# A change to a kernel

A Trainium2 kernel in raw Bass. Each change is traced through the code before it is run; then its result is given, and at the end why.

## The inputs

From the reference program:

~~~python
kernel_name = 'mk_gnn_ffn_d2_gnn_r32_5b02e3'
~~~

The reference program's inputs, by name, type and shape:

~~~text
x: float32 [96, 1024]
src: int32 [3072]
dst: int32 [3072]
edge_type_5: int32 [3072]
L0_gnn_edge_type_weights: float32 [4]
L0_gnn_wq: float32 [1024, 1024]
L0_gnn_bq: float32 [1024]
L0_gnn_wk: float32 [1024, 1024]
L0_gnn_bk: float32 [1024]
L0_gnn_wv: float32 [1024, 1024]
L0_gnn_bv: float32 [1024]
L0_gnn_wiq: float32 [1024, 1024]
L0_gnn_biq: float32 [1024]
L0_gnn_wik: float32 [1024, 1024]
L0_gnn_bik: float32 [1024]
L0_gnn_wiv: float32 [1024, 1024]
L0_gnn_biv: float32 [1024]
L0_gnn_wo: float32 [1024, 1024]
L0_gnn_bo: float32 [1024]
L0_ffn_centroid: float32 [8, 1024]
L0_ffn_Wg: float32 [8, 1024, 2736]
L0_ffn_bg: float32 [8, 2736]
L0_ffn_W1: float32 [8, 1024, 2736]
L0_ffn_b1: float32 [8, 2736]
L0_ffn_W2: float32 [8, 2736, 1024]
L0_ffn_b2: float32 [8, 1024]
L1_gnn_W: float32 [1024, 1024]
L1_gnn_b: float32 [1024]
L1_ffn_rhs: float32 [1024, 1024]
~~~

## The kernel

This version passes the check below. Parts that the changes do not touch are left out, as marked.

~~~python
import numpy as np
import concourse.bass as bass
from concourse import mybir
from contextlib import ExitStack
def gnn_moe_gcn_int8_kernel(nc, x_in, src_in, dst_in, etype_in, etw_in,
                            wq, bq, wk, bk, wv, bv, wiq, biq, wik, bik, wiv, biv, wo, bo,
                            centroid, Wg, bg, W1, b1, W2, b2, gcn_w, gcn_b, rhs_in, out):
    F32, BF16, I32 = mybir.dt.float32, mybir.dt.bfloat16, mybir.dt.int32
    ALU, ACT, AX = mybir.AluOpType, mybir.ActivationFunctionType, mybir.AxisListType
    P = 128
    N, D = x_in.shape
    KD = D // P
    HALF = D // 2
    HC = HALF // P
    NE, _, FF = Wg.shape
    FC = -(-FF // P)
    CW = [min(P, FF - P * c) for c in range(FC)]
    EDGES = src_in.shape[0]
    EC = EDGES // P
    DH = 64
    HEADS = D // DH
    NTYPES = etw_in.shape[0]
    LN_EPS, NEG, INT8_MAX = 1e-5, -1e30, 127.0
# ... lines 24 to 34 stand in the diff
        return 2 if kind == DOWN and group_width(g) % P else 1
    def slot_parts(s):
        return sum(parts(g, k) for g in range(len(GROUPS)) for k in range(3) if slot_of(g, k) == s)
    def slot_parts_until(g, kind):
        return sum(parts(h, kind) for h in range(g + 1) if slot_of(h, kind) == slot_of(g, kind))
# ... lines 40 to 64 stand in the diff
    def taken(i):
        who = TGROUPS[i][1]
        return who, sum(w == who for _, w in TGROUPS[:i + 1])
    VECTORS = [bq, biq, bk, bik, bv, biv]
    C_BG = len(VECTORS) * KD
    C_B1 = C_BG + NE * FC
    C_CEN = C_B1 + NE * FC
    NCOLS = C_CEN + KD * NE
    ctx = ExitStack()
    with ctx:
        def sb(name, shape, dt=F32):
            return ctx.enter_context(nc.sbuf_tensor(name, shape, dt))
# ... lines 77 to 84 stand in the diff
        we_b = sb("we_b", [P, NE, N])
        silu = sb("silu", [P, 2, N])
        hid = sb("hid", [P, 2, N])
        hT = sb("hT", [P, 2, N])
        ident = sb("ident", [P, P])
# ... lines 90 to 92 left out
        dinv = sb("dinv", [N, 1])
        ones = sb("ones", [P, P])
        stats = sb("stats", [N, 12])
# ... lines 96 to 167 stand in the diff
        gate_bank, up_bank, acc_bank = tbank[0:2], tbank[2:4], obank
        s_const = sem("s_const")
        s_rows0 = sem("s_rows0")
        s_x = sem("s_x")
# ... lines 172 to 178 stand in the diff
        s_ta = sem("s_ta")
        s_o = sem("s_o")
        s_od = sem("s_od")
        s_s = sem("s_s")
        s_sd = sem("s_sd")
# ... lines 184 to 188 left out
        s_ln = sem("s_ln")
        s_erow = sem("s_erow")
# ... lines 191 to 204 left out
        s_init = sem("s_init")
# ... lines 206 to 216 left out
        s_rq = sem("s_rq")
# ... lines 218 to 220 left out
        s_res = sem("s_res")
        s_out = sem("s_out")
        block = ctx.enter_context(nc.Block())
# ... lines 224 to 245 stand in the diff
                    s = slot_of(g, kind)
                    release(e, g, kind)
                    sp.dma_start(ring[:, s, 0:KD * w].rearrange("p (k w) -> p k w", w=w),
                                 src[e, :, c0:c0 + w].rearrange("(k p) w -> p k w", p=P)).then_inc(s_full[s], 16)
# ... lines 250 to 252 left out
                dst = ring[:, s, :].rearrange("p (c d) -> p c d", d=D)
                sp.dma_start(dst[:, 0:whole, :], W2[e, c0:c0 + whole * P, :].rearrange("(c p) d -> p c d", p=P)
                             ).then_inc(s_full[s], 16)
# ... lines 256 to 273 stand in the diff
            sp.wait_ge(s_out, 32)
        @block.gpsimd
        def _(pool):
# ... lines 277 to 281 left out
            nc.gpsimd.memset(bg_rows, 0.0).then_inc(s_rows0, 1)
            nc.gpsimd.memset(b1_rows, 0.0).then_inc(s_rows0, 1)
# ... lines 284 to 288 left out
            nc.gpsimd.memset(ones[:, :], 1.0).then_inc(s_const, 1)
# ... lines 290 to 301 left out
            wait_taken(pool, ("edges", 0))
# ... lines 303 to 305 left out
            last.then_inc(s_1h, 1)
            pool.wait_ge(s_cval, 1)
            for c in range(EC):
# ... lines 309 to 329 stand in the diff
            for k, (v, t) in enumerate(((src_in, 0), (dst_in, 1), (etype_in, 2))):
# ... lines 331 to 337 stand in the diff
                act.dma_start(rows[FC - 1:FC, :, 0:CW[-1]], v[:, (FC - 1) * P:FF].rearrange("e (c j) -> c e j", c=1)
                              ).then_inc(s_rows, 16)
            act.dma_start(cen, centroid).then_inc(s_rows, 16)
            act.dma_start(etw, etw_in.partition_broadcast(N)).then_inc(s_small, 16)
            act.dma_start(b2_sb, b2).then_inc(s_small, 16)
            act.dma_start(bo_row, bo.partition_broadcast(1)).then_inc(s_small, 16)
            def deviation(n):
                act.wait_ge(s_var, n + 1)
                nc.scalar.activation(dev[:, :], mv[:, 2:3], ACT.Sqrt).then_inc(s_dev, 1)
            def take(name, dst, src):
                i = TINDEX[name]
                act.wait_ge(s_t, i + 1)
                nc.scalar.copy(dst, src).then_inc(s_ta, 1)
            def take_weights(m, hf):
# ... lines 352 to 374 stand in the diff
                    take(name, PT[:, 4 * j:4 * j + 4, :],
                         tbank[TINDEX[name] % TB][0:N, 0:4 * N].rearrange("p (h n) -> p h n", n=N))
            deviation(1)
            act.wait_ge(s_ln, 2)
            nc.scalar.activation(v2, ln, ACT.Square, accum_out=sc[:, 0:1]).then_inc(s_xsq, 1)
            name = ("x1", 1)
            take(name, aT[:, HC:KD, :], tbank[TINDEX[name] % TB][:, 0:HC * N].rearrange("p (k n) -> p k n", n=N))
            act.wait_ge(s_gd, 1)
# ... lines 383 to 394 stand in the diff
                    w = CW[c]
                    act.wait_ge(s_gate, e * FC + c + 1)
                    act.wait_ge(s_ufree, e * FC + c + 1)
                    nc.scalar.activation(silu[0:w, c % 2, :], gate_bank[c % 2][0:w, 0:N], ACT.Silu,
                                         bias=cols[0:w, bass.ds(e * FC + (C_BG + c), 1)]).then_inc(s_gfree, 1)
# ... lines 400 to 411 left out
        def _(dve):
            chain = [0]
            def link(ins):
# ... lines 415 to 449 stand in the diff
            wait_taken(dve, ("edges", 0))
            link(nc.vector.tensor_scalar(code[:, 0, :], eT[:, 2, :], 0.0, float(NTYPES), ALU.is_equal, ALU.mult))
            link(nc.vector.tensor_tensor(code[:, 0, :], code[:, 0, :], eT[:, 2, :], ALU.add))
# ... lines 453 to 455 left out
            def later_same_edge(j):
                dve.wait_ge(s_s, S_KEY + j + 1)
                if j:
                    dve.wait_ge(s_sd, S_KEY + j)
# ... lines 460 to 463 left out
                last.then_inc(s_sd, 1)
            def last_edges(j):
                dve.wait_ge(s_s, S_CODE + j + 1)
                nc.vector.reduce_max(best[:, j, :], sbank[(S_CODE + j) % 2][0:N, 0:4 * N]
                                     .rearrange("p (c m) -> p m c", m=N), AX.X).then_inc(s_sd, 1)
# ... lines 469 to 496 left out
            def softmax_a():
                dve.wait_ge(s_sd, S_SC + 4)
                link(nc.vector.reduce_max(mx[:, 0, :], S, AX.X))
                nc.vector.tensor_tensor(S, S, heads(mx[:, 0, :]), ALU.subtract).then_inc(s_sub, 1)
            def softmax_b():
# ... lines 502 to 504 left out
                nc.vector.tensor_tensor(S, S, heads(mx[:, 2, :]), ALU.mult).then_inc(s_prob, 1)
            def side_work(f):
                if f < 3:
                    later_same_edge(2 * f)
                    later_same_edge(2 * f + 1)
                if f == 2:
                    dve.wait_ge(s_sd, S_KEY + 6)
                    nc.vector.scalar_tensor_tensor(code[:, 1, :], dup, 0.0, code[:, 0, :], ALU.is_equal,
                                                   ALU.mult).then_inc(s_cval, 1)
                if f == 3:
                    adjacency()
                if 4 <= f < 7:
                    last_edges(2 * (f - 4))
                    last_edges(2 * (f - 4) + 1)
                if f == 6:
                    mask_values()
                if f == 7:
# ... lines 522 to 543 stand in the diff
                if taken(TINDEX[name])[0] == "v":
                    take(name, PT[:, 4 * j:4 * j + 4, :], chunks(tbank[TINDEX[name] % TB][0:N, 0:4 * N]))
            for hf in range(2):
                j = S_PV + hf
                dve.wait_ge(s_s, j + 1)
                nc.vector.tensor_tensor(outT[:, hf * HC:(hf + 1) * HC, :], chunks(sbank[j % 2][:, 0:HC * N]),
                                        cols[:, LIV * KD + hf * HC:LIV * KD + (hf + 1) * HC]
                                        .rearrange("p (k n) -> p k n", n=1).to_broadcast([P, HC, N]),
                                        ALU.add).then_inc(s_sd, 1)
            for hf in range(2):
                xs = x[:, hf * HALF:(hf + 1) * HALF]
                dve.wait_ge(s_o, 2 * LO + hf + 1)
                nc.vector.tensor_tensor(xs, xs, obank[hf][0:N, :], ALU.add).then_inc(s_od, 1)
            dve.wait_ge(s_od, 2 * LO + 2)
# ... lines 558 to 580 left out
            nc.vector.tensor_scalar(dist[:, 7, :], dist[:, 6, :], sc[:, 4:5], None, ALU.mult).then_inc(s_we, 1)
            take(("we", 0), weT, tbank[TINDEX[("we", 0)] % TB][0:NE, 0:N])
            for hf in range(2):
                j = S_WE + hf
                dve.wait_ge(s_s, j + 1)
                nc.vector.tensor_copy(we_b[:, hf * 4:hf * 4 + 4, :], chunks(sbank[j % 2][:, 0:4 * N])
                                      ).then_inc(s_sd, 1)
# ... lines 588 to 599 stand in the diff
                    dve.wait_ge(s_up, e * FC + c + 1)
                    dve.wait_ge(s_gfree, e * FC + c + 3)
                    nc.vector.scalar_tensor_tensor(hid[0:w, c % 2, :], up_bank[c % 2][0:w, 0:N],
                                                   cols[0:w, bass.ds(e * FC + (C_B1 + c), 1)], silu[0:w, c % 2, :],
                                                   ALU.add, ALU.mult).then_inc(s_ufree, 1)
                    dve.wait_ge(s_ufree, e * FC + c + 3)
# ... lines 606 to 615 stand in the diff
                        dve.wait_ge(s_rscale, e + 1)
                        nc.vector.reciprocal(rinv[:, 0, :], rmax).then_inc(s_rinv, 1)
                        nc.vector.tensor_copy(rscale[:, bass.ts(e, P)], rmax)
            dve.wait_ge(s_hfree, CHUNKS + 2)
            nc.vector.tensor_copy(yT[:, 0:HC, :], chunks(acc_bank[0][:, 0:HC * N])).then_inc(s_y, 1)
            for hf in range(2):
# ... lines 622 to 624 left out
                nc.vector.tensor_tensor(xs, xs, sbank[j % 2][0:N, :], ALU.add).then_inc(s_sd, 1)
            dve.wait_ge(s_sd, S_Y + 2)
# ... lines 627 to 629 left out
            nc.vector.tensor_copy(zT[:, 0:HC, :], chunks(sbank[j % 2][:, 0:HC * N])).then_inc(s_sd, 1)
            dve.wait_ge(s_z, 1)
            dve.wait_ge(s_s, S_ROW + 1)
            nc.vector.tensor_copy(row_sum, sbank[S_ROW % 2][0:1, 0:N]).then_inc(s_sd, 1)
# ... lines 634 to 646 left out
            nc.vector.tensor_scalar(qb, qf, ROUND, None, ALU.subtract).then_inc(s_q, 1)
            name = ("q", 0)
            take(name, qT[:, 0:HC, :], chunks(tbank[TINDEX[name] % TB][:, :].bitcast(BF16)[:, 0:HC * N]))
            for hf in range(2):
                cut = slice(hf * HALF, (hf + 1) * HALF)
                dve.wait_ge(s_o, O_INT8 + hf + 1)
                link(nc.vector.scalar_tensor_tensor(res[:, cut], obank[hf][0:N, :], sc[:, 6:7], rscale[0:N, cut],
                                                    ALU.mult, ALU.mult))
                nc.vector.tensor_tensor(res[:, cut], res[:, cut], x[:, cut], ALU.add).then_inc(s_res, 1)
        @block.tensor
        def _(pe):
            def open_bank(name):
                i = TINDEX[name]
                if i >= TB:
                    who, n = taken(i - TB)
# ... lines 662 to 670 stand in the diff
                        last = nc.tensor.transpose(b[:, c * P:(c + 1) * P],
                                                   ring[:, s, c * D + k * P:c * D + (k + 1) * P], ident[:, :])
                    last.then_inc(s_t, 1)
            def transpose_rows(name, src):
                for hf in range(2):
                    b = open_bank((name, hf))
                    for c in range(HC):
                        k = hf * HC + c
                        last = nc.tensor.transpose(b[:, c * N:(c + 1) * N], src[:, k * P:(k + 1) * P],
                                                   ident[0:N, 0:N])
                    last.then_inc(s_t, 1)
            def side(j):
                if j >= 2:
                    pe.wait_ge(s_sd, j - 1)
                return sbank[j % 2]
            def product(j):
                if j >= 2:
                    pe.wait_ge(s_od, j - 1)
# ... lines 689 to 708 stand in the diff
                for e in range(NE):
                    nc.tensor.transpose(b[:, first + e * FC:first + (e + 1) * FC], rows[:, e, :], ident[0:FC, 0:FC])
            for k in range(KD):
# ... lines 712 to 724 stand in the diff
                b = side(S_KEY + j)
                for c in range(4):
# ... lines 727 to 743 left out
            def scores(r):
                for par in range(2):
                    b = side(S_SC + 2 * r + par)
                    rows = slice(DH * par, DH * (par + 1))
# ... lines 748 to 751 left out
            def side_work(f):
                if f < 3:
                    spread_keys(2 * f)
                    spread_keys(2 * f + 1)
                if f == 3:
                    pe.wait_ge(s_1h, 1)
                    count_edges()
                if f == 4:
                    pe.wait_ge(s_dcode, 1)
                if 4 <= f < 7:
                    spread_codes(2 * (f - 4))
                    spread_codes(2 * (f - 4) + 1)
                if f == 7:
                    pe.wait_ge(s_od, 2 * LIK + 2)
# ... lines 766 to 788 stand in the diff
                for i in range(4):
                    last = nc.tensor.transpose(b[0:N, i * N:(i + 1) * N], S[:, 4 * j + i, :], ident[0:N, 0:N])
                last.then_inc(s_t, 1)
# ... lines 792 to 799 left out
            pe.wait_ge(s_sd, S_PV + 2)
            for k in (KD - 2, KD - 1):
# ... lines 802 to 808 stand in the diff
            pe.wait_ge(s_csq, 1)
            b = side(S_DIST)
# ... lines 811 to 813 left out
            nc.tensor.matmul(b[0:N, 0:NE], spread(csq[:, 0:1], N), ident[0:NE, 0:NE], start=False, stop=True).then_inc(s_s, 1)
            pe.wait_ge(s_we, 1)
            b = open_bank(("we", 0))
            nc.tensor.transpose(b[0:NE, 0:N], dist[:, 7, :], ident[0:N, 0:N]).then_inc(s_t, 1)
# ... lines 818 to 823 left out
            for hf in range(2):
                pe.wait_ge(s_od, O_GCN)
                b = acc_bank[hf]
                for c in range(HC):
                    k = hf * HC + c
# ... lines 829 to 843 stand in the diff
                off = (c - GROUPS[g][0]) * P
                gw = group_width(g)
                for kind, b, s_done, s_free in ((GATE, gate_bank[c % 2], s_gate, s_gfree),
                                                (UP, up_bank[c % 2], s_up, s_ufree)):
                    if c == GROUPS[g][0]:
                        wait_loaded(e, g, kind)
                    pe.wait_ge(s_free, e * FC + c + 1)
# ... lines 851 to 855 left out
            def contract(e, c):
                g, w = group_of[c], CW[c]
                if c == GROUPS[g][0]:
                    wait_loaded(e, g, DOWN)
                pe.wait_ge(s_h, e * FC + c + 1)
# ... lines 861 to 879 left out
            pe.wait_ge(s_ln, 3)
            for hf in range(2):
# ... lines 882 to 884 left out
                    last = nc.tensor.matmul(b[:, c * N:(c + 1) * N], ln_t[:, k * P:(k + 1) * P], adjT[:, :],
                                            start=True, stop=True)
                last.then_inc(s_s, 1)
            nc.tensor.matmul(side(S_ROW)[0:1, 0:N], ones[0:N, 0:1], adjT[:, :], start=True, stop=True).then_inc(s_s, 1)
# ... lines 889 to 895 stand in the diff
                for c in range(HC):
                    k = hf * HC + c
                    last = nc.tensor.transpose(b[:, c * N:(c + 1) * N], qb[:, k * P:(k + 1) * P], ident_b[0:N, 0:N])
                last.then_inc(s_t, 1)
            wait_x_stage(pe, "q")
            pe.wait_ge(s_rq, 4 * NE)
            for hf in range(2):
# ... lines 903 to 906 left out
                last.then_inc(s_o, 1)
# ... lines 908 to 912 left out
def kernel(**inputs):
# ... lines 914 to 919 left out
    for name in _INS:
        a = _np.ascontiguousarray(inputs[name])
        arrays[f"in_{name}_dram"] = a
        args.append(nc.dram_tensor(f"in_{name}_dram", a.shape, _mybir.dt.from_np(a.dtype), kind="ExternalInput").ap())
    for i, (shape, dtype) in enumerate(_OUTS):
        dt = _mybir.dt.from_np(_np.dtype(dtype))
        args.append(nc.dram_tensor(f"out_{i}_dram", shape, dt, kind="ExternalOutput").ap())
# ... lines 927 to 930 left out
~~~

## The check

Each version is built for the chip and then run in the instruction-level simulator with its race detector on. The run must end, and the outputs must be finite and agree with the reference within bounds. A version can fail by a data race, a semaphore race, a deadlock, NaN or inf, wrong values, a read of memory that it has not written, or a refusal by the build. The simulator fills memory that was never written with NaN and refuses most reads of bytes that still belong to an earlier tile.

## Change 1, to the kernel above

~~~diff
--- before.py
+++ after.py
@@ -24,11 +24,12 @@
     RMAX = bass.bass_isa.ReduceOp.max
     ROUND = 1.5 * 2.0 ** 23
     SCALE = 1.0 / float(np.sqrt(np.float32(DH)))
-    SLOTS, SLOT = 6, HC * D
+    SLOTS, SLOT = 8, HC * D
     GROUPS = [range(0, 4), range(4, 8), range(8, 12), range(12, 16), range(16, 19), range(19, 22)]
     GATE, UP, DOWN = range(3)
+    DEPTH = {GATE: 3, UP: 3, DOWN: 2}
     def slot_of(g, kind):
-        return 3 * (g % 2) + kind
+        return 3 * (g % DEPTH[kind]) + kind
     def group_width(g):
         return sum(CW[c] for c in GROUPS[g])
     def parts(g, kind):
@@ -40,25 +41,27 @@
     SQUARES = [wq, wiq, wk, wik, wv, wiv, wo, gcn_w]
     LQ, LIQ, LK, LIK, LV, LIV, LO, LG = range(8)
     HALVES = 2 * len(SQUARES)
-    def half_uses(s):
-        return len(range(s, HALVES, SLOTS))
+    HSLOTS = 4
+    WT2_SLOT, EARLY_SLOT = 4, 6
+    LOAD_ORDER = [LQ, LIQ, LK, LIK, LV, LG, LIV, LO]
+    SECOND = (LIQ, LIK, LIV, LO)
+    LAST = {s: max(range(s, HALVES, HSLOTS)) for s in range(HSLOTS)}
+    QUADRANT_OUT = (LQ, LK, LV)
+    Q, B = 4, 32
+    QF = D // Q
     TGROUPS = []
     def add_groups(name, n, first=0):
         for k in range(n):
-            TGROUPS.append(((name, k), "va"[(first + k) % 2]))
-    add_groups("cols", 1)
+            TGROUPS.append(((name, k), first if first == "a" else "va"[(first + k) % 2]))
     add_groups("edges", 1, 1)
     add_groups("x0", 2)
-    add_groups(("w", 0, 0), KD)
-    add_groups(("w", 0, 1), KD)
-    for m in range(1, LO + 1):
-        add_groups(("w", m, 0), KD)
-        add_groups(("w", m, 1), KD)
+    add_groups("cols", 1)
+    for m in (LG, LO):
+        for hf in range(2):
+            add_groups(("w", m, hf), KD, "a")
     add_groups("probs", 4)
     add_groups("x1", 2)
     add_groups("we", 1)
-    add_groups(("w", LG, 0), KD)
-    add_groups(("w", LG, 1), KD)
     add_groups("q", 2)
     TINDEX = {name: i for i, (name, _) in enumerate(TGROUPS)}
     TB = 4
@@ -77,8 +80,8 @@
         def sem(name):
             return ctx.enter_context(nc.semaphore(name))
         ring = sb("ring", [P, SLOTS, SLOT])
-        wt = sb("wt", [P, 2, KD, HALF])
-        arena = sb("arena", [P, 16000])
+        wt = sb("wt", [P, KD, D])
+        arena = sb("arena", [P, 8032])
         x = sb("x", [N, D])
         aT = sb("aT", [P, KD, N])
         cols = sb("cols", [P, NCOLS])
@@ -96,72 +99,73 @@
         mv = sb("mv", [N, 4])
         dev = sb("dev", [N, 1])
         sc = sb("sc", [N, 8])
-        at = [0]
-        def carve(parts_, shape, dt=F32):
-            n = int(np.prod(shape))
+        at = {"arena": 0, "ring": 0}
+        places = {"arena": arena[:, :], "ring": ring[:, EARLY_SLOT:SLOTS, :].rearrange("p s n -> p (s n)")}
+        def carve(rows, n, dt=F32, place="arena"):
             words = n if dt != BF16 else -(-n // 2)
-            v = arena[0:parts_, at[0]:at[0] + words]
-            at[0] += words
-            if dt != F32:
-                v = v.bitcast(dt)
-            return v[:, 0:n]
-        ln = carve(N, [D])
-        linT = carve(P, [KD * N]).rearrange("p (k n) -> p k n", n=N)
-        q2T = carve(P, [KD * N]).rearrange("p (k n) -> p k n", n=N)
-        k2T = carve(P, [KD * N]).rearrange("p (k n) -> p k n", n=N)
-        v2 = carve(N, [D])
-        S = carve(N, [HEADS * N]).rearrange("p (h m) -> p h m", m=N)
-        PT = carve(N, [HEADS * N]).rearrange("p (h m) -> p h m", m=N)
-        mask = carve(N, [N])
-        b2_sb = carve(NE, [D])
-        bo_row = carve(1, [D])
-        src1h = carve(P, [EC * N], BF16).rearrange("p (c n) -> p c n", n=N)
-        dst1h = carve(P, [EC * N], BF16).rearrange("p (c n) -> p c n", n=N)
-        dcode = carve(P, [EC * N], BF16).rearrange("p (c n) -> p c n", n=N)
-        e_int = carve(EC, [3 * P], I32).rearrange("p (a j) -> p a j", j=P)
-        e_row = carve(EC, [4 * P]).rearrange("p (a j) -> p a j", j=P)
-        eT = carve(P, [4 * EC]).rearrange("p (a c) -> p a c", c=EC)
-        early_max = at[0]
-        at[0] = (ln.shape[1] + KD * N)
-        vec_rows = carve(C_BG, [P])
-        bg_rows = carve(FC, [NE * P]).rearrange("p (e j) -> p e j", j=P)
-        b1_rows = carve(FC, [NE * P]).rearrange("p (e j) -> p e j", j=P)
-        cen = carve(NE, [D])
-        sq = carve(NE, [D])
-        at[0] = max(early_max, at[0])
-        iota_n = carve(P, [N])
-        code_base = carve(P, [EC])
-        tri = carve(P, [P])
-        junk = carve(P, [4 * P], BF16).rearrange("p (c j) -> p c j", j=P)
-        dup = carve(P, [EC])
-        code = carve(P, [2 * EC]).rearrange("p (a c) -> p a c", c=EC)
-        best = carve(N, [7 * N]).rearrange("p (a m) -> p a m", m=N)
-        best_i = carve(N, [N], I32)
-        etw = carve(N, [NTYPES])
-        spw = carve(N, [3 * NTYPES]).rearrange("p (a t) -> p a t", t=NTYPES)
-        mx = carve(N, [3 * HEADS]).rearrange("p (a h) -> p a h", h=HEADS)
-        dist = carve(N, [8 * NE]).rearrange("p (a e) -> p a e", e=NE)
-        cmp = carve(N, [3 * NE * NE]).rearrange("p (a e f) -> p a e f", e=NE, f=NE)
-        weT = carve(NE, [N])
-        csq = carve(NE, [2])
+            v = places[place][0:rows, at[place]:at[place] + words]
+            at[place] += words
+            return v if dt == F32 else v.bitcast(dt)
+        def chunked(v, n):
+            return v.rearrange("p (k n) -> p k n", n=n)
+        wt2 = ring[:, WT2_SLOT:EARLY_SLOT, :].rearrange("p s (k n) -> p (s k) n", n=D)
+        def weights(m):
+            return wt2 if m in SECOND else wt[:, :, :]
+        ln = carve(N, D)
+        b2_sb = carve(NE, D)
+        bo_row = carve(1, D)
+        mask = carve(N, N)
+        start = at["arena"]
+        linT = chunked(carve(P, KD * N), N)
+        q2T = chunked(carve(P, KD * N), N)
+        k2T = chunked(carve(P, KD * N), N)
+        v2 = carve(N, D)
         outT = linT
-        assert at[0] <= arena.shape[1]
-        at[0] = 0
-        rhs = carve(P, [KD * D]).rearrange("p (k n) -> p k n", n=D)
-        rhs_q = carve(P, [KD * D], BF16).rearrange("p (k n) -> p k n", n=D)
-        rscale = carve(P, [D])
-        gcn_row = carve(1, [D])
-        rmax = carve(P, [P])
-        rtmp = carve(P, [KD * P]).rearrange("p (k n) -> p k n", n=P)
-        rinv = carve(P, [2 * P]).rearrange("p (a n) -> p a n", n=P)
-        assert at[0] <= arena.shape[1], at[0]
-        yT = ring[:, 0, 0:KD * N].rearrange("p (k n) -> p k n", n=N)
+        end = at["arena"]
+        S = chunked(carve(N, HEADS * N, place="ring"), N)
+        PT = chunked(carve(N, HEADS * N, place="ring"), N)
+        src1h = chunked(carve(P, EC * N, BF16, "ring"), N)
+        dst1h = chunked(carve(P, EC * N, BF16, "ring"), N)
+        dcode = chunked(carve(P, EC * N, BF16, "ring"), N)
+        best = chunked(carve(N, 7 * N, place="ring"), N)
+        best_i = carve(N, N, I32, "ring")
+        e_int = chunked(carve(EC, 3 * P, I32, "ring"), P)
+        eT = chunked(carve(P, 4 * EC, place="ring"), EC)
+        at["arena"], at["ring"] = start, 0
+        bg_rows = chunked(carve(FC, NE * P), P)
+        b1_rows = chunked(carve(FC, NE * P), P)
+        vec_rows = carve(C_BG, P)
+        sq = carve(NE, D)
+        cen = carve(NE, D, place="ring")
+        at["arena"] = max(end, at["arena"])
+        e_row = chunked(carve(EC, 4 * P), P)
+        iota_n = carve(P, N)
+        code_base = carve(P, EC)
+        tri = carve(P, P)
+        junk = chunked(carve(P, 4 * P, BF16), P)
+        dup = carve(P, EC)
+        code = chunked(carve(P, 2 * EC), EC)
+        etw = carve(N, NTYPES)
+        spw = chunked(carve(N, 3 * NTYPES), NTYPES)
+        mx = chunked(carve(N, 3 * HEADS), HEADS)
+        dist = chunked(carve(N, 8 * NE), NE)
+        cmp = carve(N, 3 * NE * NE).rearrange("p (a e f) -> p a e f", e=NE, f=NE)
+        weT = carve(NE, N)
+        csq = carve(NE, 2)
+        at["arena"] = 0
+        rhs_q = chunked(carve(P, KD * D, BF16), D)
+        rblk = chunked(carve(P, KD * P), P)
+        rscale = carve(P, D)
+        gcn_row = carve(1, D)
+        rmax = carve(P, P)
+        rinv = chunked(carve(P, 2 * P), P)
+        yT = chunked(ring[:, 0, 0:KD * N], N)
         ln_t = ring[0:N, 1, 0:D]
-        zT = ring[:, 2, 0:KD * N].rearrange("p (k n) -> p k n", n=N)
+        zT = chunked(ring[:, 2, 0:KD * N], N)
         row_sum = ring[0:1, 3, 0:N]
         qf = ring[0:N, 4, 0:D]
         qb = ring[0:N, 4, D:D + D // 2].bitcast(BF16)
-        qT = ring[:, 4, 2 * D:2 * D + KD * N // 2].bitcast(BF16).rearrange("p (k n) -> p k n", n=N)
+        qT = chunked(ring[:, 4, 2 * D:2 * D + KD * N // 2].bitcast(BF16), N)
         res = ring[0:N, 5, 0:D]
         bank = [ctx.enter_context(nc.psum_tensor(f"bank{i}", [P, HALF], F32)) for i in range(8)]
         tbank, obank, sbank = bank[0:4], bank[4:6], bank[6:8]
@@ -172,7 +176,9 @@
         s_edges = sem("s_edges")
         s_rows = sem("s_rows")
         s_small = sem("s_small")
-        s_late = sem("s_late")
+        s_gcnb = sem("s_gcnb")
+        s_rblk = sem("s_rblk")
+        s_wt = sem("s_wt")
         s_full = [sem(f"s_full{s}") for s in range(SLOTS)]
         s_t = sem("s_t")
         s_tv = sem("s_tv")
@@ -224,22 +230,48 @@
         S_KEY, S_ADJ, S_CODE, S_SC, S_PV, S_DIST, S_WE, S_Y, S_Z, S_ROW = 0, 6, 7, 13, 17, 19, 20, 22, 24, 26
         O_GCN, O_INT8 = 2 * LG, 2 * LG + 2
         CHUNKS = NE * FC
+        ROW_LOADS = 16 * (len(VECTORS) + 5)
+        def half_index(m, hf):
+            return 2 * LOAD_ORDER.index(m) + hf
+        def half_loads(i):
+            return Q if LOAD_ORDER[i // 2] <= LIV else 1
+        def half_loaded(i):
+            return 16 * sum(half_loads(j) for j in range(i % HSLOTS, i + 1, HSLOTS))
         def wait_taken(eng, name):
             who, n = taken(TINDEX[name])
             eng.wait_ge(s_tv if who == "v" else s_ta, n)
+        def early_tenants_gone(eng):
+            eng.wait_ge(s_sd, S_WE + 2)
+            eng.wait_ge(s_init, 1)
         def wait_x_stage(eng, n):
             wait_taken(eng, (n, 0))
             wait_taken(eng, (n, 1))
         @block.sync
         def _(sp):
+            def half_freed(i):
+                m, hf = LOAD_ORDER[i // 2], i % 2
+                if m <= LIV:
+                    sp.wait_ge(s_wt, 2 * m + hf + 1)
+                else:
+                    sp.wait_ge(s_t, TINDEX[(("w", m, hf), KD - 1)] + 1)
             sp.dma_start(x[:, :], x_in).then_inc(s_x, 16)
             for i in range(HALVES):
-                m, hf, s = i // 2, i % 2, i % SLOTS
-                if i >= SLOTS:
-                    sp.wait_ge(s_t, TINDEX[(("w", (i - SLOTS) // 2, (i - SLOTS) % 2), KD - 1)] + 1)
-                sp.dma_start(ring[:, s, :].rearrange("p (c i) -> p c i", i=D),
-                             SQUARES[m][hf * HALF:(hf + 1) * HALF, :].rearrange("(c p) i -> p c i", p=P)
-                             ).then_inc(s_full[s], 16)
+                m, hf, s = LOAD_ORDER[i // 2], i % 2, i % HSLOTS
+                if i >= HSLOTS:
+                    half_freed(i - HSLOTS)
+                if i == 3:
+                    sp.wait_ge(s_rows, ROW_LOADS)
+                if m > LIV:
+                    sp.dma_start(ring[:, s, :].rearrange("p (c i) -> p c i", i=D),
+                                 SQUARES[m][hf * HALF:(hf + 1) * HALF, :].rearrange("(c p) i -> p c i", p=P)
+                                 ).then_inc(s_full[s], 16)
+                    continue
+                w = SQUARES[m].rearrange("(o b) (q i) -> q b o i", b=B, q=Q)
+                dst = ring[:, s, :].rearrange("p (o i) -> p o i", i=QF)
+                for q in range(Q):
+                    nb = HALF // B
+                    sp.dma_start(dst[B * q:B * (q + 1), :, :], w[q, :, hf * nb:(hf + 1) * nb, :]
+                                 ).then_inc(s_full[s], 16)
             def load_group(e, g):
                 c0, w = GROUPS[g][0] * P, group_width(g)
                 for kind, src in ((GATE, Wg), (UP, W1)):
@@ -256,18 +288,32 @@
                 if w % P:
                     sp.dma_start(dst[0:w % P, whole, :], W2[e, c0 + whole * P:c0 + w, :]).then_inc(s_full[s], 16)
             def release(e, g, kind):
-                if isinstance(e, int) and g < 2:
-                    i = max(range(slot_of(g, kind), HALVES, SLOTS))
-                    sp.wait_ge(s_t, TINDEX[(("w", i // 2, i % 2), KD - 1)] + 1)
+                s = slot_of(g, kind)
+                if isinstance(e, int) and g < DEPTH[kind]:
+                    if s < HSLOTS:
+                        half_freed(LAST[s])
+                    elif s < EARLY_SLOT:
+                        sp.wait_ge(s_o, 2 * LO + 2)
+                    else:
+                        early_tenants_gone(sp)
                 else:
-                    before = GROUPS[g - 2][-1] + 1 - (FC if g < 2 else 0)
+                    d = DEPTH[kind]
+                    before = GROUPS[g - d][-1] + 1 - (FC if g < d else 0)
                     done = {GATE: s_gate, UP: s_up, DOWN: s_hfree}[kind]
                     sp.wait_ge(done, e * FC + before + (2 if kind == DOWN else 0))
+            def load_block(e):
+                if not isinstance(e, int):
+                    sp.wait_ge(s_rq, 4 * e)
+                sp.dma_start(rblk, rhs_in.rearrange("(k p) (b n) -> b p k n", p=P, n=P)[e]).then_inc(s_rblk, 16)
             for g in range(len(GROUPS)):
                 load_group(0, g)
+            early_tenants_gone(sp)
+            sp.dma_start(gcn_row, gcn_b.partition_broadcast(1)).then_inc(s_gcnb, 16)
+            load_block(0)
             with sp.Fori(1, NE) as e:
                 for g in range(len(GROUPS)):
                     load_group(e, g)
+                load_block(e)
             for hf in range(2):
                 sp.wait_ge(s_res, hf + 1)
                 sp.dma_start(out[:, hf * HALF:(hf + 1) * HALF], res[:, hf * HALF:(hf + 1) * HALF]).then_inc(s_out, 16)
@@ -309,21 +355,19 @@
                 last = nc.gpsimd.tensor_scalar(dcode[:, c, :], iota_n, eT[:, 1, c:c + 1], code[:, 1, c:c + 1],
                                                ALU.is_equal, ALU.mult)
             last.then_inc(s_dcode, 1)
-            pool.wait_ge(s_late, 32)
             for e in range(NE):
-                blk = rhs.rearrange("p k (b n) -> p b k n", n=P)[:, e, :, :]
                 blk_q = rhs_q.rearrange("p k (b n) -> p b k n", n=P)[:, e, :, :]
                 pool.wait_ge(s_rmax, e + 1)
                 nc.gpsimd.partition_all_reduce(rinv[:, 1, :], rmax, P, RMAX).then_inc(s_rall, 1)
                 pool.wait_ge(s_rinv, e + 1)
-                nc.gpsimd.tensor_tensor(rtmp, blk, rinv[:, 0:1, :].to_broadcast([P, KD, P]),
+                nc.gpsimd.tensor_tensor(rblk, rblk, rinv[:, 0:1, :].to_broadcast([P, KD, P]),
                                         ALU.mult).then_inc(s_rq, 1)
                 pool.wait_ge(s_rq, 4 * e + 1)
-                nc.gpsimd.tensor_scalar(rtmp, rtmp, INT8_MAX, -INT8_MAX, ALU.min, ALU.max).then_inc(s_rq, 1)
+                nc.gpsimd.tensor_scalar(rblk, rblk, INT8_MAX, -INT8_MAX, ALU.min, ALU.max).then_inc(s_rq, 1)
                 pool.wait_ge(s_rq, 4 * e + 2)
-                nc.gpsimd.tensor_scalar(rtmp, rtmp, ROUND, ROUND, ALU.add, ALU.subtract).then_inc(s_rq, 1)
+                nc.gpsimd.tensor_scalar(rblk, rblk, ROUND, ROUND, ALU.add, ALU.subtract).then_inc(s_rq, 1)
                 pool.wait_ge(s_rq, 4 * e + 3)
-                nc.gpsimd.tensor_copy(blk_q, rtmp).then_inc(s_rq, 1)
+                nc.gpsimd.tensor_copy(blk_q, rblk).then_inc(s_rq, 1)
                 pool.wait_ge(s_rq, 4 * e + 4)
         @block.scalar
         def _(act):
@@ -331,7 +375,12 @@
                 act.dma_start(e_int[:, t, :], v.rearrange("(c j) -> c j", j=P)).then_inc(s_edges, 16)
             act.wait_ge(s_rows0, 2)
             for i, v in enumerate(VECTORS):
-                act.dma_start(vec_rows[i * KD:(i + 1) * KD, :], v.rearrange("(k j) -> k j", j=P)).then_inc(s_rows, 16)
+                rows = vec_rows[i * KD:(i + 1) * KD, :]
+                if i in QUADRANT_OUT:
+                    act.dma_start(rows.rearrange("k (q b) -> k q b", b=B), v.rearrange("(q k b) -> k q b", q=Q, b=B)
+                                  ).then_inc(s_rows, 16)
+                else:
+                    act.dma_start(rows, v.rearrange("(k j) -> k j", j=P)).then_inc(s_rows, 16)
             for rows, v in ((bg_rows, bg), (b1_rows, b1)):
                 act.dma_start(rows[0:FC - 1, :, :], v[:, 0:(FC - 1) * P].rearrange("e (c j) -> c e j", j=P)
                               ).then_inc(s_rows, 16)
@@ -352,23 +401,38 @@
                 for k in range(KD):
                     name = (("w", m, hf), k)
                     if taken(TINDEX[name])[0] == "a":
-                        take(name, wt[:, hf, k, :], tbank[TINDEX[name] % TB][:, :])
+                        take(name, weights(m)[:, k, hf * HALF:(hf + 1) * HALF], tbank[TINDEX[name] % TB][:, :])
             deviation(0)
-            take(("edges", 0), eT, tbank[1][:, 0:4 * EC].rearrange("p (a c) -> p a c", c=EC))
-            take(("x0", 1), aT[:, HC:KD, :], tbank[3][:, 0:HC * N].rearrange("p (k n) -> p k n", n=N))
+            take(("edges", 0), eT, tbank[0][:, 0:4 * EC].rearrange("p (a c) -> p a c", c=EC))
+            take(("x0", 1), aT[:, HC:KD, :], tbank[2][:, 0:HC * N].rearrange("p (k n) -> p k n", n=N))
             act.wait_ge(s_spv, 1)
             nc.scalar.activation(spw[:, 1, :], spw[:, 0, :], ACT.Exp).then_inc(s_spe, 1)
             act.wait_ge(s_spe, 1)
             nc.scalar.activation(spw[:, 2, :], spw[:, 1, :], ACT.Ln, bias=1.0).then_inc(s_spe, 1)
-            take_weights(0, 0)
-            take_weights(0, 1)
-            for m in range(LO):
-                for hf in range(2):
-                    take_weights(m + 1, hf)
+            def take_product(m, hf):
+                act.wait_ge(s_o, 2 * m + hf + 1)
+                if m == LIV:
+                    nc.scalar.copy(v2[:, hf * HALF:(hf + 1) * HALF], obank[hf][0:N, :]).then_inc(s_od, 1)
+                    return
+                dst = q2T if m == LIQ else k2T if m == LIK else linT
+                for c in range(HC):
+                    k = hf * HC + c
+                    last = nc.scalar.activation(dst[:, k, :], obank[hf][:, c * N:(c + 1) * N], ACT.Identity,
+                                                bias=cols[:, m * KD + k:m * KD + k + 1])
+                last.then_inc(s_od, 1)
+            for m in range(LIV):
+                take_product(m, 0)
+                take_product(m, 1)
+            take_weights(LG, 0)
+            take_weights(LG, 1)
             act.wait_ge(s_sd, S_ADJ + 1)
             nc.scalar.activation(sc[:, 5:6], sc[:, 1:2], ACT.Sqrt).then_inc(s_adj, 1)
             act.wait_ge(s_sub, 1)
             nc.scalar.activation(S, S, ACT.Exp).then_inc(s_exp, 1)
+            take_product(LIV, 0)
+            take_product(LIV, 1)
+            take_weights(LO, 0)
+            take_weights(LO, 1)
             for j in range(4):
                 name = ("probs", j)
                 if taken(TINDEX[name])[0] == "a":
@@ -383,12 +447,6 @@
             nc.scalar.activation(dist[:, 1, :], dist[:, 0, :], ACT.Sqrt).then_inc(s_ga, 1)
             act.wait_ge(s_gd, 2)
             nc.scalar.activation(dist[:, 3, :], dist[:, 2, :], ACT.Exp).then_inc(s_ga, 1)
-            take_weights(LG, 0)
-            take_weights(LG, 1)
-            act.wait_ge(s_sd, S_WE + 2)
-            act.wait_ge(s_init, 1)
-            act.dma_start(rhs, rhs_in.rearrange("(k p) n -> p k n", p=P)).then_inc(s_late, 16)
-            act.dma_start(gcn_row, gcn_b.partition_broadcast(1)).then_inc(s_late, 16)
             act.sem_inc(s_gfree, 2)
             with act.Fori(0, NE) as e:
                 for c in range(FC):
@@ -415,35 +473,37 @@
                 chain[0] += 1
                 ins.then_inc(s_dve, 1)
                 dve.wait_ge(s_dve, chain[0])
-            def norm(n, dst):
+            def norm(n, dst, quadrant_order=False):
                 for h in range(2):
                     link(nc.vector.bn_stats(stats[:, 6 * h:6 * h + 6], x[:, h * HALF:(h + 1) * HALF]))
                 link(nc.vector.bn_aggr(mv[:, 0:2], stats[:, :]))
                 nc.vector.tensor_scalar(mv[:, 2:3], mv[:, 1:2], LN_EPS, None, ALU.add).then_inc(s_var, 1)
                 dve.wait_ge(s_dev, n + 1)
                 link(nc.vector.reciprocal(mv[:, 3:4], dev[:, :]))
-                nc.vector.tensor_scalar(dst, x[:, :], mv[:, 0:1], mv[:, 3:4], ALU.subtract,
-                                        ALU.mult).then_inc(s_ln, 1)
+                if quadrant_order:
+                    for q in range(Q):
+                        last = nc.vector.tensor_scalar(
+                            dst.rearrange("n (k q a) -> n q k a", q=Q, a=B)[:, q],
+                            x[:, q * QF:(q + 1) * QF].rearrange("n (k a) -> n k a", a=B), mv[:, 0:1], mv[:, 3:4],
+                            ALU.subtract, ALU.mult)
+                else:
+                    last = nc.vector.tensor_scalar(dst, x[:, :], mv[:, 0:1], mv[:, 3:4], ALU.subtract, ALU.mult)
+                last.then_inc(s_ln, 1)
             def take(name, dst, src):
                 dve.wait_ge(s_t, TINDEX[name] + 1)
                 nc.vector.tensor_copy(dst, src).then_inc(s_tv, 1)
-            def take_weights(m, hf):
-                for k in range(KD):
-                    name = (("w", m, hf), k)
-                    if taken(TINDEX[name])[0] == "v":
-                        take(name, wt[:, hf, k, :], tbank[TINDEX[name] % TB][:, :])
             def chunks(v, n=N):
                 return v.rearrange("p (k n) -> p k n", n=n)
             dve.wait_ge(s_x, 16)
-            norm(0, ln)
+            norm(0, ln, True)
             dve.wait_ge(s_edges, 48)
             link(nc.vector.tensor_copy(e_row[:, 0:3, :], e_int))
             nc.vector.scalar_tensor_tensor(e_row[:, 3, :], e_row[:, 0, :], float(N), e_row[:, 1, :],
                                            ALU.mult, ALU.add).then_inc(s_erow, 1)
-            take(("cols", 0), cols[:, :], tbank[0][:, 0:NCOLS])
+            take(("x0", 0), aT[:, 0:HC, :], chunks(tbank[1][:, 0:HC * N]))
+            take(("cols", 0), cols[:, :], tbank[3][:, 0:NCOLS])
             nc.vector.scalar_tensor_tensor(sq, cen, -0.5, cen, ALU.mult, ALU.mult, accum_out=csq[:, 0:1]).then_inc(s_csq, 1)
             dve.wait_ge(s_const, 6)
-            take(("x0", 0), aT[:, 0:HC, :], chunks(tbank[2][:, 0:HC * N]))
             dve.wait_ge(s_small, 48)
             link(nc.vector.tensor_scalar(spw[:, 0, :], etw, -1.0, None, ALU.mult))
             nc.vector.tensor_tensor(spw[:, 0, :], spw[:, 0, :], etw, ALU.min).then_inc(s_spv, 1)
@@ -522,22 +582,33 @@
                     scores(0)
                 if f == 8:
                     scores(1)
-                    softmax_a()
-            LIN = {LQ: linT, LIQ: q2T, LK: linT, LIK: k2T, LV: linT}
-            take_weights(0, 0)
-            take_weights(0, 1)
-            for m in range(LO):
-                for hf in range(2):
-                    dve.wait_ge(s_o, 2 * m + hf + 1)
-                    if m in LIN:
-                        nc.vector.tensor_tensor(
-                            LIN[m][:, hf * HC:(hf + 1) * HC, :], chunks(obank[hf][:, 0:HC * N]),
-                            cols[:, m * KD + hf * HC:m * KD + (hf + 1) * HC].rearrange("p (k n) -> p k n", n=1)
-                            .to_broadcast([P, HC, N]), ALU.add).then_inc(s_od, 1)
+            def transpose_weights(i):
+                m, hf = i // 2, i % 2
+                i = half_index(m, hf)
+                s = i % HSLOTS
+                dve.wait_ge(s_full[s], half_loaded(i))
+                if m >= 2:
+                    dve.wait_ge(s_o, 2 * (m - 2) + 2)
+                nb = HALF // B
+                src = ring[:, s, :].rearrange("p (o k a) -> p k o a", k=KD, a=B)
+                for k in range(KD):
+                    row = weights(m)[:, k, :]
+                    if m in QUADRANT_OUT:
+                        dst = row.rearrange("p (j r b) -> p r j b", r=Q, b=B)[:, 2 * hf:2 * hf + 2]
+                        last = nc.vector.transpose(dst, src[:, k].rearrange("p (r j) a -> p r j a", r=2))
                     else:
-                        nc.vector.tensor_copy(v2[:, hf * HALF:(hf + 1) * HALF], obank[hf][0:N, :]).then_inc(s_od, 1)
-                    take_weights(m + 1, hf)
-                    side_work(2 * m + hf)
+                        dst = row[:, hf * HALF:(hf + 1) * HALF].rearrange("p (o b) -> p o b", b=B)
+                        last = nc.vector.transpose(dst, src[:, k])
+                last.then_inc(s_wt, 1)
+            for i in range(2 * LIV):
+                transpose_weights(i)
+                if i >= 4:
+                    side_work(i - 4)
+            for f in range(2 * LIV - 4, 9):
+                side_work(f)
+            softmax_a()
+            transpose_weights(2 * LIV)
+            transpose_weights(2 * LIV + 1)
             softmax_b()
             for j in range(4):
                 name = ("probs", j)
@@ -588,12 +659,9 @@
             dve.wait_ge(s_adj, 1)
             link(nc.vector.reciprocal(dinv[:, :], sc[:, 5:6]))
             link(nc.vector.tensor_scalar(adjT[:, :], adjT[:, :], dinv[:, :], None, ALU.mult))
-            take_weights(LG, 0)
-            take_weights(LG, 1)
             dve.sem_inc(s_ufree, 2)
-            dve.wait_ge(s_late, 32)
             with dve.Fori(0, NE) as e:
-                blk = rhs.rearrange("p k (b n) -> p b n k", n=P)[:, e, :, :]
+                blk = rblk.rearrange("p k n -> p n k")
                 we_e = we_b[:, e, :]
                 for c in range(FC):
                     w = CW[c]
@@ -606,10 +674,11 @@
                     dve.wait_ge(s_hfree, e * FC + c + 1)
                     nc.vector.tensor_tensor(hT[0:w, c % 2, :], hid[0:w, c % 2, :], we_e[0:w, :],
                                             ALU.mult).then_inc(s_h, 1)
-                    if c == 1:
+                    if c == FC // 2:
+                        dve.wait_ge(s_rblk, 16 * e + 16)
                         nc.vector.tensor_reduce(rmax, blk, AX.X, ALU.max, apply_absolute_value=True
                                                 ).then_inc(s_rmax, 1)
-                    if c == 12:
+                    if c == FC - 3:
                         dve.wait_ge(s_rall, e + 1)
                         nc.vector.tensor_scalar(rmax, rinv[:, 1, :], 1e-12, 1.0 / INT8_MAX,
                                                 ALU.max, ALU.mult).then_inc(s_rscale, 1)
@@ -662,9 +731,9 @@
                     pe.wait_ge(s_tv if who == "v" else s_ta, n)
                 return tbank[i % TB]
             def transpose_weights(m, hf):
-                i = 2 * m + hf
-                s = i % SLOTS
-                pe.wait_ge(s_full[s], 16 * (i // SLOTS + 1))
+                i = half_index(m, hf)
+                s = i % HSLOTS
+                pe.wait_ge(s_full[s], half_loaded(i))
                 for k in range(KD):
                     b = open_bank((("w", m, hf), k))
                     for c in range(HC):
@@ -689,20 +758,29 @@
                 return obank[j % 2]
             def linear_T(m, hf, src):
                 b = product(2 * m + hf)
+                w = weights(m)
                 for c in range(HC):
+                    col = hf * HALF + c * P
                     for k in range(KD):
-                        last = nc.tensor.matmul(b[:, c * N:(c + 1) * N], wt[:, hf, k, c * P:(c + 1) * P],
+                        last = nc.tensor.matmul(b[:, c * N:(c + 1) * N], w[:, k, col:col + P],
                                                 src[:, k, :], start=(k == 0), stop=(k == KD - 1))
                 last.then_inc(s_o, 1)
-            def linear_rows(b, hf, src, bias_l=None, bias_r=None):
+            def linear_rows(b, hf, w, src, bias_l=None, bias_r=None):
                 for k in range(KD):
-                    last = nc.tensor.matmul(b[0:N, :], src[:, k, :], wt[:, hf, k, :], start=(k == 0),
+                    last = nc.tensor.matmul(b[0:N, :], src[:, k, :], w[:, k, hf * HALF:(hf + 1) * HALF], start=(k == 0),
                                             stop=(k == KD - 1 and bias_l is None))
                 if bias_l is not None:
                     last = nc.tensor.matmul(b[0:N, :], bias_l, bias_r, start=False, stop=True)
                 last.then_inc(s_o, 1)
             pe.wait_ge(s_const, 1)
-            pe.wait_ge(s_rows, 16 * (len(VECTORS) + 5))
+            b = open_bank(("edges", 0))
+            pe.wait_ge(s_erow, 1)
+            for a in range(4):
+                last = nc.tensor.transpose(b[:, a * EC:(a + 1) * EC], e_row[:, a, :], ident[0:EC, 0:EC])
+            last.then_inc(s_t, 1)
+            pe.wait_ge(s_ln, 1)
+            transpose_rows("x0", ln)
+            pe.wait_ge(s_rows, ROW_LOADS)
             b = open_bank(("cols", 0))
             nc.tensor.transpose(b[:, 0:C_BG], vec_rows, ident[0:C_BG, 0:C_BG])
             for first, rows in ((C_BG, bg_rows), (C_B1, b1_rows)):
@@ -712,13 +790,6 @@
                 last = nc.tensor.transpose(b[:, C_CEN + k * NE:C_CEN + (k + 1) * NE], cen[:, k * P:(k + 1) * P],
                                            ident[0:NE, 0:NE])
             last.then_inc(s_t, 1)
-            b = open_bank(("edges", 0))
-            pe.wait_ge(s_erow, 1)
-            for a in range(4):
-                last = nc.tensor.transpose(b[:, a * EC:(a + 1) * EC], e_row[:, a, :], ident[0:EC, 0:EC])
-            last.then_inc(s_t, 1)
-            pe.wait_ge(s_ln, 1)
-            transpose_rows("x0", ln)
             def spread(column, n):
                 return column.to_broadcast([column.shape[0], n])
             def spread_keys(j):
@@ -766,23 +837,23 @@
                     scores(0)
                 if f == 8:
                     scores(1)
-            transpose_weights(0, 0)
-            transpose_weights(0, 1)
             for m in range(LO):
+                if m == LIV:
+                    transpose_weights(LG, 0)
+                    transpose_weights(LG, 1)
+                if m in QUADRANT_OUT:
+                    wait_x_stage(pe, "x0")
+                else:
+                    pe.wait_ge(s_od, 2 * m)
                 for hf in range(2):
-                    if hf == 0:
-                        if m in (LQ, LK, LV):
-                            wait_x_stage(pe, "x0")
-                        else:
-                            pe.wait_ge(s_od, 2 * m)
-                    for k in (KD - 2, KD - 1):
-                        wait_taken(pe, (("w", m, hf), k))
+                    pe.wait_ge(s_wt, 2 * m + 2 if m in QUADRANT_OUT else 2 * m + hf + 1)
                     if m == LIV:
-                        linear_rows(product(2 * m + hf), hf, linT)
+                        linear_rows(product(2 * m + hf), hf, weights(m), linT)
                     else:
-                        linear_T(m, hf, aT if m in (LQ, LK, LV) else linT)
-                    transpose_weights(m + 1, hf)
+                        linear_T(m, hf, aT if m in QUADRANT_OUT else linT)
                     side_work(2 * m + hf)
+            transpose_weights(LO, 0)
+            transpose_weights(LO, 1)
             pe.wait_ge(s_prob, 1)
             for j in range(4):
                 b = open_bank(("probs", j))
@@ -802,7 +873,7 @@
                 wait_taken(pe, (("w", LO, 1), k))
             pe.wait_ge(s_small, 48)
             for hf in range(2):
-                linear_rows(product(2 * LO + hf), hf, outT, ones[0:1, 0:N], bo_row[:, hf * HALF:(hf + 1) * HALF])
+                linear_rows(product(2 * LO + hf), hf, weights(LO), outT, ones[0:1, 0:N], bo_row[:, hf * HALF:(hf + 1) * HALF])
             pe.wait_ge(s_ln, 2)
             transpose_rows("x1", ln)
             wait_x_stage(pe, "x1")
@@ -829,15 +900,14 @@
                     last = nc.tensor.matmul(b[:, c * N:(c + 1) * N], b2_sb[:, k * P:(k + 1) * P], weT,
                                             start=(c == 0), stop=False, skip_group_check=True)
             last.then_inc(s_init, 1)
-            transpose_weights(LG, 0)
-            transpose_weights(LG, 1)
-            for k in range(KD - 4, KD):
-                wait_taken(pe, (("w", LG, 1), k))
+            for i in range(TINDEX[("q", 0)] - TB, TINDEX[("q", 0)]):
+                wait_taken(pe, TGROUPS[i][0])
             def slot_view(g, kind):
                 return ring[:, slot_of(g, kind), :]
             def wait_loaded(e, g, kind):
                 s = slot_of(g, kind)
-                pe.wait_ge(s_full[s], e * (16 * slot_parts(s)) + 16 * (half_uses(s) + slot_parts_until(g, kind)))
+                pe.wait_ge(s_full[s], e * (16 * slot_parts(s)) + (half_loaded(LAST[s]) if s < HSLOTS else 0)
+                           + 16 * slot_parts_until(g, kind))
             group_of = {c: g for g, cs in enumerate(GROUPS) for c in cs}
             def expand(e, c):
                 g, w = group_of[c], CW[c]
@@ -889,7 +959,7 @@
             pe.wait_ge(s_z, 1)
             pe.wait_ge(s_sd, S_Z + 2)
             for hf in range(2):
-                linear_rows(product(O_GCN + hf), hf, zT, row_sum, gcn_row[:, hf * HALF:(hf + 1) * HALF])
+                linear_rows(product(O_GCN + hf), hf, weights(LG), zT, row_sum, gcn_row[:, hf * HALF:(hf + 1) * HALF])
             pe.wait_ge(s_q, 1)
             for hf in range(2):
                 b = open_bank(("q", hf))[:, :].bitcast(BF16)
~~~

### Trace

1. The hunks, in order.
 - Constants: `SLOTS` 6→8, `DEPTH = {GATE: 3, UP: 3, DOWN: 2}`, new `slot_of`.
 - `HSLOTS`, `LOAD_ORDER`, `SECOND`, `LAST`, and a reordered `TGROUPS`.
 - Buffers: `wt` reshaped, `arena` 16000→8032 words, early tenants carved into ring slots 6 and 7, `wt2` in slots 4 and 5, `rhs` replaced by the block `rblk`.
 - Semaphores: `s_late` goes; `s_gcnb`, `s_rblk`, `s_wt` come.
 - SP: quadrant weight loads, `half_freed`, `release`, `load_block`.
 - Pool: quantises `rblk` in place.
 - ACT: permuted bias rows, `take_product`, `take_weights` for LG and LO only; the rhs load is removed.
 - DVE: `norm(..., True)`, 32x32 transposes of six weights, side work delayed, a wait on `s_rblk` at `c == FC // 2`.
 - PE: edges and x0 before cols, LG transposed before LIV, new waits.

2. Sizes. A bank `[P, HALF]` of fp32 is 2 KiB, so HALF=512, D=1024, KD=8, HC=4. `GROUPS` covers chunks 0 to 21, so FC=22; `we_b` is filled by two groups of four, so NE=8. The big buffers change by +2*16384 for the ring, 0 for `wt` and (16000-8032)*4 = 31872 less for the arena, a net +896 bytes per partition. Ring + wt + arena = 131072 + 32768 + 32128 = 195968 bytes against about 208 KiB. The remaining tensors depend on N and on left-out lines, so the total cannot be formed. It stays a small risk.

3. Do the permuted weights compute the same product? Ring partition 32q+b holds W[32o+b, 256q+i]. The block transpose of `src[:, k]` gives partition 32q+a, column (o,b) = W[32o+b, 256q+32k+a]. `norm` with `quadrant_order` puts x[256q+32k+a] at 128k+32q+a, so `aT` chunk k, partition 32q+a matches. For LQ, LK, LV the destination `p (j r b) -> p r j b` puts feature 256r+32j+b at column 128j+32r+b, so `linT` has the same order. The bias view `(q k b) -> k q b` for vectors 0, 2, 4 agrees. LIQ, LIK, LIV write natural columns. The Trainium skill's Vector page describes the transpose as independent 32×32 blocks, which is what this uses. The values agree.

4. Are `wt` and `wt2` overwritten early? `dve.wait_ge(s_o, 2 * (m - 2) + 2)`: m=2 waits 2 (LQ done), m=4 waits 6 (LK done), m=5 waits 8 (LIK done). LG enters `wt` through PE transposes issued after LV's matmuls, and LO enters `wt2` after LIV's. MATMULs complete in program order, so both close.

5. Does the delayed side work cross PE's waits? DVE does `side_work(0)` after transpose 4, which needs `s_o` ≥ 2. PE reaches 2 before its `side_work(1)`, which wants `s_sd` ≥ 1 and 2; these come from DVE `side_work(0)`. Middle: DVE transpose 8 needs `s_o` ≥ 6; PE gives 6 with LK's second half, before its `side_work(5)` wants `s_sd` 8 and 9. Last: `side_work(6)` to `side_work(8)` follow transpose 9, and PE's `scores(1)` wants 14 and 15, which DVE's copies for `scores(0)` supply. No cycle in this phase.

6. Half slots. Halves 0 to 15 go to slots i%4. A quadrant half adds 4*16=64, an LG or LO half adds 16, and `half_loaded` sums exactly these. Half 12 (LIV) waits `s_wt` ≥ 9; half 14 (LO) waits for LG's last transpose. `s_od` now has ACT for 1 to 12 and DVE for 13 and 14; PE waits for the LO weights, taken by ACT after its LIV copies, before LO's product, so the counts stay separate.

7. T groups: edges is 0, x0 is 1 and 2, cols is 3, matching `tbank[0]`, `[1]`, `[2]`, `[3]`. `("q", 0)` has index 4+32+4+2+1=43, so PE waits for groups 39 to 42, which cover all four banks before the gate and up products.

8. Early tenants of slots 6 and 7 (S, PT, one-hots, best, e_int, eT, cen) are released by `early_tenants_gone`: `s_sd` ≥ 22 and `s_init` ≥ 1. Only gate and up of g=2 use these slots at e=0. `cen` shares words with S, and S is written after the cols transposes and `sq`. That closes.

9. The expert stream on SP at e=0. The code is `for g in range(len(GROUPS)): load_group(0, g)`, then `early_tenants_gone(sp)`, the `gcn_row` load, and only then `load_block(0)`. These are all on one sequencer, so `s_rblk` gets its first 16 only after every wait of the six groups has passed. What do those groups wait for?
 - g=0, 1: slots 0 to 5, released by weight halves and `s_o` ≥ 14.
 - g=2: gate and up by the early tenants; DOWN has d=2, before=4, `s_hfree` ≥ 6.
 - g=3: gate and up `>= 4`; DOWN before=8, `s_hfree` ≥ 10.
 - g=4: gate and up `>= 8`; DOWN before=12, `s_hfree` ≥ 14.
 - g=5: gate and up `>= 12`; DOWN before=`GROUPS[3][-1] + 1`=16, `s_hfree` ≥ 18.

 The call of `release` for DOWN lies in left-out lines; the printed entry `DOWN: s_hfree` and its `+ 2` exist for that call alone.

10. What does `s_hfree` ≥ 18 need? DVE waits `s_hfree` ≥ e*FC+c+1 before writing `hT[c % 2]`, and `CHUNKS + 2` after the loop, so the count is 2 plus the contracted chunks. 18 means chunk 15 is contracted. `contract` waits `s_h` ≥ e*FC+c+1, so chunk 15 needs `s_h` ≥ 16 from DVE.

11. Can DVE reach chunk 15? By hand at e=0: c=0 to 10 have no new wait. At c=11 DVE writes `hT` (`s_h`=12), then `if c == FC // 2:` is true and `dve.wait_ge(s_rblk, 16 * e + 16)` wants 16. Everything later on DVE stands behind it. With `s_h`=12, PE can contract chunks 0 to 11, so `s_hfree` reaches at most 14. That admits g=4's DOWN load and g=5's gate and up loads, but not g=5's DOWN load at 18.

12. Does another producer of `s_rblk` exist? The only printed increment is in `load_block`, its first call being `load_block(0)` after the group loop. ACT's former load of `rhs`, issued before the expert loop, is deleted. The cycle is closed: DVE at c=11 waits for `load_block(0)`; SP waits before it for contraction of chunk 15; PE waits for `s_h` 16; DVE owns that. No timing avoids it.

13. Remaining places. `load_block(e)` for e≥1 has the same placement and would meet the same cycle. Reuse of `rblk` is ordered by `s_rq` ≥ 4e. No printed line waits on `s_gcnb`; PE reads `gcn_row` after pool and DVE work that depends on `s_rblk`. That could be a race at the end, but left-out lines might hold the wait, and it lies beyond the hang.

14. Weighing. Space is a small unproved risk at the build. The `gcn_row` read is reached only after all experts. The cycle of steps 9 to 12 is certain on every schedule and arises in the first expert. The forecast is a hang, with SP held at the sixth group's DOWN release and DVE at `s_rblk` ≥ 16.

Verdict before the run: it deadlocks (chance of passing: 4 in 100).

### Result

The version deadlocked.

~~~text
DeadlockException: Deadlock detected!
simulate(): machine quiescent with 47 timeline(s) still parked — deadlock:
  core 0 I-1410: parked on SemWait { wait: SyncWait { sync_type: semaphore, id: 107, ant_name: Some("s_rblk"), wait_mode: sem_ge_reg, wait_value: None, wait_reg: Some("DVE_tmp_1407") }, receive_overhead_ns: 7 }
  core 0 I-155: parked on SemWait { wait: SyncWait { sync_type: semaphore, id: 152, ant_name: Some("s_hfree"), wait_mode: sem_ge_imm, wait_value: Some(18), wait_reg: None }, receive_overhead_ns: 0 }
  core 0 I-2883: parked on SemWait { wait: SyncWait { sync_type: semaphore, id: 151, ant_name: Some("s_h"), wait_mode: sem_ge_reg, wait_value: None, wait_reg: Some("PE_tmp_2829") }, receive_overhead_ns: 29 }
[cut]
~~~

## Trying a fix

Steps 9 to 12: `I-1410` is DVE on `s_rblk`, `I-155` SP on `s_hfree` 18, `I-2883` PE on `s_h`. The block load must precede group 5's DOWN load for every expert. Step 13's `s_gcnb` needs a wait too: older left-out lines cannot name it.

~~~diff
--- before.py
+++ after.py
@@ -308,11 +308,13 @@
             for g in range(len(GROUPS)):
                 load_group(0, g)
-            early_tenants_gone(sp)
+                if g == 2:
+                    early_tenants_gone(sp)
+                    load_block(0)
             sp.dma_start(gcn_row, gcn_b.partition_broadcast(1)).then_inc(s_gcnb, 16)
-            load_block(0)
             with sp.Fori(1, NE) as e:
                 for g in range(len(GROUPS)):
                     load_group(e, g)
-                load_block(e)
+                    if g == 2:
+                        load_block(e)
             for hf in range(2):
                 sp.wait_ge(s_res, hf + 1)
@@ -960,4 +962,5 @@
             pe.wait_ge(s_sd, S_Z + 2)
             for hf in range(2):
+                pe.wait_ge(s_gcnb, 16)
                 linear_rows(product(O_GCN + hf), hf, weights(LG), zT, row_sum, gcn_row[:, hf * HALF:(hf + 1) * HALF])
             pe.wait_ge(s_q, 1)
~~~

After group 2, SP has waited only for `s_hfree` 6 at e=0, so the block load no longer needs chunk 11 or 15. Later blocks wait for `s_rq` 4e, which needs only the previous expert, already fully loaded. Each expert still adds 16 to `s_rblk`, and no space is added. The `s_gcnb` wait orders the bias read. The remaining risk is a second fault in the expert loop or the tail, which the hang kept from running. Chance of passing: 83 in 100.

The patched version passed the check.

The run confirms that the patched order completes and passes; it was not run on a chip. It does not test the `s_gcnb` wait alone. The first hunk cures the hang; the second only adds the `s_gcnb` wait. The forecast's "waited only for `s_hfree` 6" is false: SP has also waited for weight halves, `s_o` 14, `s_sd` 22 and `s_init`. The added `early_tenants_gone(sp)` repeats a wait. Given up: from the second expert on, groups 3 to 5 now queue behind `s_rq`. The try's "must precede" is too strict: DVE's wait could instead move to c=16, since `s_hfree` 18 needs only chunk 15; that was not run.

## Why change 1 failed

The deciding rule comes from the code: one queue's waits precede its own later load. The kernel before the change had ACT load `rhs` before its expert loop, outside SP's queue, so no wait of the expert stream stood in front of it.

A chip would hang too, since no timing supplies the missing increment; not run there.

The trace in hindsight. Steps 9 to 12 decided it. The DOWN call of `release` rested on left-out lines, and the message settles it.

Step 8 is false in "Only gate and up of g=2 use these slots at e=0": g=5 has 3 * (5 % 3) = 6, so its gate and up use slots 6 and 7 too, after waits of 12. Step 6 is false in "half 14 (LO) waits for LG's last transpose": it waits for half 10, LG's first half, at `s_t` ≥ 12; LG's last is 20.

Step 13 leaves open that left-out lines hold the wait on `s_gcnb`. They cannot, since the change introduces that name and does not touch them. The patched version adds `pe.wait_ge(s_gcnb, 16)`; no run showed the race itself. The space doubt of step 2 is settled by the build reaching simulation.

To carry over. When a load moves onto a queue that also streams recycled slots, list every wait issued before it on that queue and compare the progress they require with the point where the consumer stops for that load.
